# Low halves of weight chunks 3 to 13 formed by a negated copy on the scalar engine and an accumulating DMA, instead of a subtraction on the vector and GpSimd engines

A Trainium2 kernel in raw Bass, reviewed for correctness before it was run.

## The reference

~~~python
import numpy as np
import jax
import jax.numpy as jnp
def _softmax(x, axis=-1):
    return jax.nn.softmax(x, axis=axis)
def _gelu(x):
    return jax.nn.gelu(x, approximate=True)
def _silu(x):
    return jax.nn.silu(x)
def _sigmoid(x):
    return jax.nn.sigmoid(x)
def _layernorm(x, axis=-1, eps=1e-05):
    m = jnp.mean(x, axis=axis, keepdims=True)
    v = jnp.var(x, axis=axis, keepdims=True)
    return (x - m) / jnp.sqrt(v + eps)
def _scatter_add(tgt, idx, src, axis=0):
    return tgt.at[idx].add(src)
def _segment_sum(src, seg, n):
    return jax.ops.segment_sum(src, seg, n)
kernel_name = 'mk_seq_preln_d1_jaxref_r8_ccb9d7'
def setup_inputs(seed: int=0):
    np.random.seed(seed)
    _w = jnp.asarray
    def _L0_attn_setup():
        import jax, jax.numpy as jnp
        import numpy as np
        B, S, D = (2, 512, 256)
        H, HKV, DH = (16, 4, 128)
        CHUNK = 64
        GROUPS = H // HKV
        def _alibi_slopes(n_heads):
            i = jnp.arange(1, n_heads + 1, dtype=jnp.float32)
            return jnp.exp2(-8.0 * i / n_heads)
        def _rope(x):
            s, d = (x.shape[2], x.shape[3])
            inv_freq = 1.0 / 10000.0 ** (jnp.arange(0, d, 2, dtype=jnp.float32) / d)
            freqs = jnp.arange(s, dtype=jnp.float32)[:, None] * inv_freq[None, :]
            cos = jnp.concatenate([jnp.cos(freqs), jnp.cos(freqs)], axis=-1)
            sin = jnp.concatenate([jnp.sin(freqs), jnp.sin(freqs)], axis=-1)
            x1, x2 = (x[..., :d // 2], x[..., d // 2:])
            rot = jnp.concatenate([-x2, x1], axis=-1)
            return x * cos[None, None] + rot * sin[None, None]
        def _lightning_attn(q, k, v):
            b, h, s, dh = q.shape
            nc = s // CHUNK
            lam = _alibi_slopes(h)
            r = jnp.arange(CHUNK, dtype=jnp.float32)
            diff = r[:, None] - r[None, :]
            diag = jnp.where(diff >= 0, jnp.exp(-lam[:, None, None] * diff), 0.0)
            q_dec = jnp.exp(-lam[:, None] * (r + 1.0))
            k_dec = jnp.exp(-lam[:, None] * (CHUNK - 1.0 - r))
            blk = jnp.exp(-lam * CHUNK)
            qc = q.reshape(b, h, nc, CHUNK, dh).transpose(2, 0, 1, 3, 4)
            kc = k.reshape(b, h, nc, CHUNK, dh).transpose(2, 0, 1, 3, 4)
            vc = v.reshape(b, h, nc, CHUNK, dh).transpose(2, 0, 1, 3, 4)
            def step(kv, inp):
                qi, ki, vi = inp
                scores = jnp.einsum('bhid,bhjd->bhij', qi, ki) * diag[None]
                o_intra = jnp.einsum('bhij,bhje->bhie', scores, vi)
                o_inter = jnp.einsum('bhid,bhde->bhie', qi * q_dec[None, :, :, None], kv)
                kv = blk[None, :, None, None] * kv + jnp.einsum('bhjd,bhje->bhde', ki * k_dec[None, :, :, None], vi)
                return (kv, o_intra + o_inter)
            kv0 = jnp.zeros((b, h, dh, dh), q.dtype)
            _, o = jax.lax.scan(step, kv0, (qc, kc, vc))
            return o.transpose(1, 2, 0, 3, 4).reshape(b, h, s, dh)
        key = jax.random.key(seed)
        ks = jax.random.split(key, 5)
        sc = 0.02
        return {'x': jax.random.normal(ks[0], (B, S, D), jnp.float32), 'wq': jax.random.normal(ks[1], (H * DH, D), jnp.float32) * sc, 'wk': jax.random.normal(ks[2], (HKV * DH, D), jnp.float32) * sc, 'wv': jax.random.normal(ks[3], (HKV * DH, D), jnp.float32) * sc, 'wo': jax.random.normal(ks[4], (D, H * DH), jnp.float32) * sc}
    _L0_attn_in = _L0_attn_setup()
    def _L0_ffn_setup():
        import jax, jax.numpy as jnp
        import numpy as np
        B, S, D, H = (4, 256, 256, 1024)
        def fwht(x):
            orig_shape = x.shape
            n = orig_shape[-1]
            x = x.reshape(-1, n)
            h = 1
            while h < n:
                xb = x.reshape(-1, n // (2 * h), 2, h)
                a = xb[:, :, 0, :]
                b = xb[:, :, 1, :]
                x = jnp.stack([a + b, a - b], axis=2).reshape(-1, n)
                h *= 2
            scale = jnp.asarray(1.0 / np.sqrt(n), dtype=x.dtype)
            return (x * scale).reshape(orig_shape)
        key = jax.random.key(seed)
        kx, k1, k2, k3 = jax.random.split(key, 4)
        x = jax.random.normal(kx, (B, S, D), dtype=jnp.float32)
        W1 = jax.random.normal(k1, (H, D), dtype=jnp.float32) * (1.0 / np.sqrt(D))
        W2 = jax.random.normal(k2, (D, H), dtype=jnp.float32) * (1.0 / np.sqrt(H))
        W3 = jax.random.normal(k3, (H, D), dtype=jnp.float32) * (1.0 / np.sqrt(D))
        return {'x': x, 'W1': W1, 'W2': W2, 'W3': W3}
    _L0_ffn_in = _L0_ffn_setup()
    _d = {'L0_attn_x': _L0_attn_in['x'], 'L0_attn_wq': _L0_attn_in['wq'], 'L0_attn_wk': _L0_attn_in['wk'], 'L0_attn_wv': _L0_attn_in['wv'], 'L0_attn_wo': _L0_attn_in['wo'], 'L0_ffn_W1': _L0_ffn_in['W1'], 'L0_ffn_W2': _L0_ffn_in['W2'], 'L0_ffn_W3': _L0_ffn_in['W3']}
    _x0 = _d['L0_attn_x']
    _d['L0_attn_x'] = jax.random.normal(jax.random.fold_in(jax.random.key(seed), 1), (4, 256, 256), dtype=_x0.dtype)
    del _x0
    return _d
def reference(L0_attn_x, L0_attn_wq, L0_attn_wk, L0_attn_wv, L0_attn_wo, L0_ffn_W1, L0_ffn_W2, L0_ffn_W3):
    def _L0_attn_ref(x, wq, wk, wv, wo):
        import jax, jax.numpy as jnp
        import numpy as np
        B, S, D = (2, 512, 256)
        H, HKV, DH = (16, 4, 128)
        CHUNK = 64
        GROUPS = H // HKV
        def _alibi_slopes(n_heads):
            i = jnp.arange(1, n_heads + 1, dtype=jnp.float32)
            return jnp.exp2(-8.0 * i / n_heads)
        def _rope(x):
            s, d = (x.shape[2], x.shape[3])
            inv_freq = 1.0 / 10000.0 ** (jnp.arange(0, d, 2, dtype=jnp.float32) / d)
            freqs = jnp.arange(s, dtype=jnp.float32)[:, None] * inv_freq[None, :]
            cos = jnp.concatenate([jnp.cos(freqs), jnp.cos(freqs)], axis=-1)
            sin = jnp.concatenate([jnp.sin(freqs), jnp.sin(freqs)], axis=-1)
            x1, x2 = (x[..., :d // 2], x[..., d // 2:])
            rot = jnp.concatenate([-x2, x1], axis=-1)
            return x * cos[None, None] + rot * sin[None, None]
        def _lightning_attn(q, k, v):
            b, h, s, dh = q.shape
            nc = s // CHUNK
            lam = _alibi_slopes(h)
            r = jnp.arange(CHUNK, dtype=jnp.float32)
            diff = r[:, None] - r[None, :]
            diag = jnp.where(diff >= 0, jnp.exp(-lam[:, None, None] * diff), 0.0)
            q_dec = jnp.exp(-lam[:, None] * (r + 1.0))
            k_dec = jnp.exp(-lam[:, None] * (CHUNK - 1.0 - r))
            blk = jnp.exp(-lam * CHUNK)
            qc = q.reshape(b, h, nc, CHUNK, dh).transpose(2, 0, 1, 3, 4)
            kc = k.reshape(b, h, nc, CHUNK, dh).transpose(2, 0, 1, 3, 4)
            vc = v.reshape(b, h, nc, CHUNK, dh).transpose(2, 0, 1, 3, 4)
            def step(kv, inp):
                qi, ki, vi = inp
                scores = jnp.einsum('bhid,bhjd->bhij', qi, ki) * diag[None]
                o_intra = jnp.einsum('bhij,bhje->bhie', scores, vi)
                o_inter = jnp.einsum('bhid,bhde->bhie', qi * q_dec[None, :, :, None], kv)
                kv = blk[None, :, None, None] * kv + jnp.einsum('bhjd,bhje->bhde', ki * k_dec[None, :, :, None], vi)
                return (kv, o_intra + o_inter)
            kv0 = jnp.zeros((b, h, dh, dh), q.dtype)
            _, o = jax.lax.scan(step, kv0, (qc, kc, vc))
            return o.transpose(1, 2, 0, 3, 4).reshape(b, h, s, dh)
        b, s, _ = x.shape
        q = jnp.einsum('bsd,ed->bse', x, wq).reshape(b, s, H, DH).transpose(0, 2, 1, 3)
        k = jnp.einsum('bsd,ed->bse', x, wk).reshape(b, s, HKV, DH).transpose(0, 2, 1, 3)
        v = jnp.einsum('bsd,ed->bse', x, wv).reshape(b, s, HKV, DH).transpose(0, 2, 1, 3)
        q = _rope(q)
        k = _rope(k)
        k = jnp.repeat(k, GROUPS, axis=1)
        v = jnp.repeat(v, GROUPS, axis=1)
        o = _lightning_attn(q, k, v)
        o = o.transpose(0, 2, 1, 3).reshape(b, s, H * DH)
        return jnp.einsum('bse,de->bsd', o, wo)
    def _L0_ffn_ref(x, W1, W2, W3):
        import jax, jax.numpy as jnp
        import numpy as np
        B, S, D, H = (4, 256, 256, 1024)
        def fwht(x):
            orig_shape = x.shape
            n = orig_shape[-1]
            x = x.reshape(-1, n)
            h = 1
            while h < n:
                xb = x.reshape(-1, n // (2 * h), 2, h)
                a = xb[:, :, 0, :]
                b = xb[:, :, 1, :]
                x = jnp.stack([a + b, a - b], axis=2).reshape(-1, n)
                h *= 2
            scale = jnp.asarray(1.0 / np.sqrt(n), dtype=x.dtype)
            return (x * scale).reshape(orig_shape)
        up_gate = jnp.einsum('bsd,hd->bsh', x, W1)
        up_lin = jnp.einsum('bsd,hd->bsh', x, W3)
        hidden = jax.nn.silu(up_gate) * up_lin
        hidden = fwht(hidden)
        out = jnp.einsum('bsh,dh->bsd', hidden, W2)
        return out
    x = L0_attn_x
    x = x + _L0_attn_ref(_layernorm(x, axis=-1), L0_attn_wq, L0_attn_wk, L0_attn_wv, L0_attn_wo)
    x = x + _L0_ffn_ref(_layernorm(x, axis=-1), L0_ffn_W1, L0_ffn_W2, L0_ffn_W3)
    return x
_drawn_inputs = setup_inputs
def setup_inputs(seed=0):
    import zlib
    import numpy as np
    out = dict(_drawn_inputs(seed))
    spreads = {}
    factors = {}
    for name, (base, spread) in spreads.items():
        noise = np.random.default_rng([zlib.crc32(name.encode()), seed]).standard_normal(out[name].shape)
        drawn = base * np.exp(spread * noise) if base else spread * noise
        out[name] = jnp.asarray(drawn.astype(out[name].dtype))
    for name, factor in factors.items():
        out[name] = (out[name] * factor).astype(out[name].dtype)
    return out
~~~

## The kernel before

This version passed the check below.

Parts that the change does not touch are left out, as marked.

~~~python
from contextlib import ExitStack
import numpy as np
import concourse.bass as bass
from concourse import mybir
F32 = mybir.dt.float32
F32R = mybir.dt.float32r
ALU = mybir.AluOpType
ACT = mybir.ActivationFunctionType
P = 128
D = 256
KD = D // P
SEQ = 256
NSEQ = 4
HALVES = 2
TOK = NSEQ * SEQ // HALVES
BH = TOK // SEQ
TT = TOK // P
HEADS = 16
KVH = 4
PAIRS = HEADS // 2
PPG = PAIRS // KVH
HID = 1024
HT = HID // P
EPS = 1e-5
UNITS = HALVES * PAIRS
CH = 1024
AT_K, AT_V, AT_Q, AT_O = 0, CH, 2 * CH, 6 * CH
W_COLS = 10 * CH
AT_W2 = AT_K
AT_FF = AT_Q
CHUNKS = [("wv", 0, AT_V), ("wq", 0, AT_Q), ("wk", 0, AT_K), ("wq", 1, AT_Q + CH), ("wo", 0, AT_O),
          ("wq", 2, AT_Q + 2 * CH), ("wo", 1, AT_O + CH), ("wq", 3, AT_Q + 3 * CH), ("wo", 2, AT_O + 2 * CH),
          ("wo", 3, AT_O + 3 * CH),
          ("w1", 0, AT_FF), ("w3", 0, AT_FF + CH), ("w1", 1, AT_FF + 2 * CH), ("w3", 1, AT_FF + 3 * CH),
          ("w2", 0, AT_W2), ("w2", 1, AT_W2 + CH)]
CHUNK_NO = {(w, i): n for n, (w, i, _) in enumerate(CHUNKS)}
SLOTS = 3
FIRST_CHUNKS = 5
FIRST = ((2, 0, D), (1, 0, D), (1, D, 2 * D))
FIRST_OF = {n: at for n, _, at in FIRST}
WARM_FIRST, WARM_NEXT = 13, 1
LOW_ON_DVE = (0, 3, 5, 7)
START = [("X", 0, k) for k in range(KD)] + [("K", 0, 0), ("Q", 0, 0), ("Q", 0, 1), ("V", 0, 0), ("V", 0, 1), ("V", 0, 2), ("V", 0, 3), ("Q", 0, 2), ("Q", 0, 3)]
def queries(u):
    c, p = divmod(u + 2, PAIRS)
    return [("Q", c, 2 * p), ("Q", c, 2 * p + 1)] if u + 2 < UNITS else []
def key(u):
    c, p = divmod(u + 2, PAIRS)
    return [("K", c, p // PPG)] if u + 2 < UNITS and p % PPG == 0 else []
def values(u):
    return [("V", 1, t) for t in range(TT)] if u == PAIRS else []
def turned(u):
    c, p = divmod(u, PAIRS)
    return [("X", c + 1, k) for k in range(KD)] if p == PAIRS - 3 else []
def unit_chunk(u):
    if u < PAIRS:
        return FIRST_CHUNKS + u if FIRST_CHUNKS + u < CHUNK_NO[("w1", 0)] else None
    return {9: CHUNK_NO[("w1", 0)], 11: CHUNK_NO[("w3", 0)],
            12: CHUNK_NO[("w1", 1)], 13: CHUNK_NO[("w3", 1)]}.get(u)
LIN = START + [i for u in range(UNITS) for i in values(u)[:2] + queries(u) + values(u)[2:] + key(u) + turned(u)]
LIN_NO = {item: n for n, item in enumerate(LIN)}
ROPE = [i for i in LIN if i[0] in "KQ"]
ROPE_NO = {item: n for n, item in enumerate(ROPE)}
V_NO = {item: n for n, item in enumerate(i for i in LIN if i[0] == "V")}
X_NO = {item: n for n, item in enumerate(i for i in LIN if i[0] == "X")}
SUM_ON_DVE = (0, 1, 2, 3)
ROPE_LOW_ON_DVE = (0, 1, 2, 3)
S_FIRST0, S_SECOND, S_FIRST1 = range(3)
S_OF_SEQ = (S_FIRST0, S_FIRST1)
W2_TILES = 4
FIRST_UNIT = 4
def build(nc, x, wk, wv, wq, wo, w1, w3, w2, cos, sin, decay, ident, hadamard, out):
    dram = {"wk": wk, "wv": wv, "wq": wq, "wo": wo, "w1": w1, "w3": w3, "w2": w2}
    with ExitStack() as ctx:
        def sb(name, shape, dt=F32):
            return ctx.enter_context(nc.sbuf_tensor(name, shape, dt))
        def sem(name):
            return ctx.enter_context(nc.semaphore(name))
        w_hi = sb("w_hi", [P, W_COLS], F32R)
        w_lo = sb("w_lo", [P, W_COLS], F32R)
        w_raw = sb("w_raw", [P, SLOTS, CH])
        x_sb = sb("x_sb", [P, HALVES * TT, D])
        xn = sb("xn", [P, TT, D])
# ... lines 84 to 108 left out
        bank = [ctx.enter_context(nc.psum_tensor(f"bank{i}", [P, 512], F32)) for i in range(8)]
# ... lines 110 to 119 left out
        hid_hi = v_hid[:, :, :].rearrange("p a (h t) -> p (a h) t", t=TOK)
        hid_lo = q_hid[:, :, :].rearrange("p a (h t) -> p (a h) t", t=TOK)
        xn_flat = xn[:, :, :].rearrange("p t d -> p (t d)")
        x_loaded = [sem(f"x_loaded{i}") for i in range(NSEQ)]
        ident_loaded, tables_loaded = sem("ident_loaded"), sem("tables_loaded")
        first_loaded = [sem(f"first_loaded{i}") for i in range(len(FIRST))]
        first_hi, first_lo = sem("first_hi"), sem("first_lo")
        decay_loaded = [sem(f"decay_loaded{i}") for i in range(4)]
        had_loaded = sem("had_loaded")
        w_loaded = [sem(f"w_loaded{s}") for s in range(SLOTS)]
        stored, zeroed = sem("stored"), sem("zeroed")
        w_hi_done, had_done = sem("w_hi_done"), sem("had_done")
        w_lo_dve, w_lo_pool = sem("w_lo_dve"), sem("w_lo_pool")
        stats_done, mv_done, eps_done = sem("stats_done"), sem("mv_done"), sem("eps_done")
        half_set, rstd_done = sem("half_set"), sem("rstd_done")
        xn_dve, xn_act = sem("xn_dve"), sem("xn_act")
        shift_done = sem("shift_done")
        lin_full, lin_free = sem("lin_full"), sem("lin_free")
        x_hi_done, v_hi_done = sem("x_hi_done"), sem("v_hi_done")
        swapped, rope_parts = sem("swapped"), sem("rope_parts")
        rope_sum_dve, rope_sum_pool = sem("rope_sum_dve"), sem("rope_sum_pool")
        rope_lo_dve, rope_lo_pool = sem("rope_lo_dve"), sem("rope_lo_pool")
        rope_hi = sem("rope_hi")
        s_full, mask_done, p_hi_done = sem("s_full"), sem("mask_done"), sem("p_hi_done")
        p_lo_done = sem("p_lo_done")
        o_full, o_hi_done, o_lo_done = sem("o_full"), sem("o_hi_done"), sem("o_lo_done")
        y_full, x2_done = sem("y_full"), sem("x2_done")
        up_full, silu_done, hid_done = sem("up_full"), sem("silu_done"), sem("hid_done")
        hid_hi_done, hid_lo_done = sem("hid_hi_done"), sem("hid_lo_done")
        fly_done, w2_hi_done, w2_lo_done = sem("fly_done"), sem("w2_hi_done"), sem("w2_lo_done")
        t_full, t_hi_done, t_free = sem("t_full"), sem("t_hi_done"), sem("t_free")
        down_full, out_done = sem("down_full"), sem("out_done")
        block = ctx.enter_context(nc.Block())
        def wait_low_weights(engine, n):
            on_dve = sum(m <= n for m in LOW_ON_DVE)
            if n in LOW_ON_DVE:
                engine.wait_ge(w_lo_dve, on_dve)
            else:
                engine.wait_ge(w_lo_pool, n + 1 - on_dve)
        def wait_rope_sum(engine, r):
            on_dve = sum(m <= r for m in SUM_ON_DVE)
            if r in SUM_ON_DVE:
                engine.wait_ge(rope_sum_dve, on_dve)
            else:
                engine.wait_ge(rope_sum_pool, r + 1 - on_dve)
        def wait_rope_low(engine, r):
            on_dve = sum(m <= r for m in ROPE_LOW_ON_DVE)
            if r in ROPE_LOW_ON_DVE:
                engine.wait_ge(rope_lo_dve, on_dve)
            else:
                engine.wait_ge(rope_lo_pool, r + 1 - on_dve)
        def lin_bank(n):
            return bank[n] if n < len(bank) else bank[n % 2]
# ... lines 173 to 176 left out
            return q_hi[:, n // 2 % 2, n % 2, :], q_lo[:, n // 2 % 2, n % 2, :]
        def w2_part(w, m):
            return w[:, AT_W2 + m * 512:AT_W2 + (m + 1) * 512]
        def w2_tile(w, h):
            return w[:, AT_W2:AT_W2 + 2 * CH].rearrange("p (c a d) -> p c a d", c=2, a=HT)[:, :, h, :]
        @block.sync
        def _(sp):
            def load_first(i):
                n, a, b = FIRST[i]
                w, j, _ = CHUNKS[n]
                sp.dma_start(w_raw[:, n % SLOTS, a:b], dram[w][j][:, a:b]).then_inc(first_loaded[i], 16)
            def load_chunk(n):
                if n >= SLOTS:
                    wait_low_weights(sp, n - SLOTS)
                w, i, _ = CHUNKS[n]
                a = FIRST_OF.get(n, 0)
                sp.dma_start(w_raw[:, n % SLOTS, a:], dram[w][i][:, a:]).then_inc(w_loaded[n % SLOTS], 16)
            def load_x(i):
                sp.dma_start(x_sb[:, 2 * i:2 * i + 2, :], x[i]).then_inc(x_loaded[i], 16)
            def load_decay(i):
                sp.dma_start(decay_sb[:, 4 * i:4 * i + 4, :], decay[i]).then_inc(decay_loaded[i], 16)
            load_x(0)
            load_first(0)
            load_first(1)
            load_first(2)
            load_chunk(0)
            load_chunk(1)
            sp.dma_start(cos_sb[:], cos).then_inc(tables_loaded, 16)
            sp.dma_start(sin_sb[:], sin).then_inc(tables_loaded, 16)
            load_chunk(2)
            sp.wait_ge(first_lo, len(FIRST))
            load_chunk(3)
            load_decay(0)
# ... lines 210 to 215 left out
            load_decay(3)
            sp.dma_start(had_raw[:], hadamard).then_inc(had_loaded, 16)
            for n in range(6, len(CHUNKS)):
                load_chunk(n)
            for n in (0, 1, 2, 3, 4, 6):
                sp.wait_ge(out_done, n + 1)
                sp.dma_start(out[n], x_sb[:, n, :]).then_inc(stored, 16)
            sp.wait_ge(stored, 16 * HALVES * TT)
        @block.tensor
        def _(pe):
# ... lines 226 to 242 left out
            def turn_first(b):
                o = lin_bank(LIN_NO[("X", 0, b)])
                for t in (2 * b, 2 * b + 1):
# ... lines 246 to 249 left out
                    for k in range(KD):
                        at = k * SEQ + t % 2 * P
                        last = pe.transpose(o[:, at:at + P], xn[:, t, k * P:(k + 1) * P], ident_sb[:])
                last.then_inc(lin_full, 1)
            def warm(times):
# ... lines 255 to 258 left out
            def project(item):
# ... lines 260 to 264 left out
                else:
                    wait_low_weights(pe, CHUNK_NO[chunk])
                at = (AT_K if kind == "K" else AT_Q) + h * KD * P
                for k in range(KD):
                    pe.wait_ge(lin_free, LIN_NO[("X", c, k)] + 1)
                    a = slice(at + k * P, at + (k + 1) * P)
                    last = product(o[:], w_hi[:, a], w_lo[:, a], xt_hi[:, k, :], xt_lo[:, k, :],
                                   k == 0, k == KD - 1)
                last.then_inc(lin_full, 1)
            def project_part(item, b):
                kind, c, h = item
                o = lin_wait(item)
                pe.wait_ge(first_lo, 1 if kind == "K" else 2 + h)
                at = (AT_K if kind == "K" else AT_Q) + h * KD * P
                i = slice(b * SEQ, (b + 1) * SEQ)
                for k in range(KD):
                    pe.wait_ge(x_hi_done, b + 1)
                    a = slice(at + k * P, at + (k + 1) * P)
                    pe.matmul(o[:, i], w_hi[:, a], xt_hi[:, k, i], start=k == 0, stop=False)
                    pe.matmul(o[:, i], w_lo[:, a], xt_hi[:, k, i], start=False, stop=False)
                for k in range(KD):
                    pe.wait_ge(lin_free, LIN_NO[("X", 0, b)] + 1)
                    a = slice(at + k * P, at + (k + 1) * P)
                    last = pe.matmul(o[:, i], w_hi[:, a], xt_lo[:, k, i], start=False, stop=k == KD - 1)
                if b:
                    last.then_inc(lin_full, 1)
            def project_values(c, t):
# ... lines 292 to 294 left out
                for k in range(KD):
                    a, b = slice(t * P, (t + 1) * P), slice(AT_V + k * 512, AT_V + (k + 1) * 512)
                    last = product(o[:], xt_hi[:, k, a], xt_lo[:, k, a], w_hi[:, b], w_lo[:, b],
                                   k == 0, k == KD - 1)
                last.then_inc(lin_full, 1)
# ... lines 300 to 367 left out
            def transform(m):
# ... lines 369 to 376 left out
                pe.matmul(t_bank[m % 2][:], had[:], w2_part(w_hi, m), start=True, stop=False)
                pe.matmul(t_bank[m % 2][:], had[:], w2_part(w_lo, m), start=False, stop=True).then_inc(t_full, 1)
            def down(c, h, tiles):
                pe.wait_ge(hid_lo_done, c * HT + h + 1)
# ... lines 381 to 393 left out
            def fill(items):
                for item in items:
                    if item[0] == "X":
                        turn(*item[1:])
                    elif item[0] == "V":
                        project_values(*item[1:])
                    else:
# ... lines 401 to 451 left out
            attend(3, 0)
            for u in range(FIRST_UNIT, UNITS + 1):
                if u < UNITS:
                    scores(u, S_FIRST0)
# ... lines 456 to 495 left out
        def _(act):
            def high_first(i):
                n, a, b = FIRST[i]
                at = CHUNKS[n][2]
                act.wait_ge(first_loaded[i], 16)
                act.activation(w_hi[:, at + a:at + b], w_raw[:, n % SLOTS, a:b], ACT.Copy).then_inc(first_hi, 1)
            def high_weights(n):
                _, _, at = CHUNKS[n]
                a = FIRST_OF.get(n, 0)
                act.wait_ge(w_loaded[n % SLOTS], 16 * (n // SLOTS + 1))
                if n >= CHUNK_NO[("w1", 0)]:
                    i = (at - AT_Q) // CH
                    act.wait_ge(lin_full, LIN_NO[("Q", 1, 4 * i + 3)] + 1)
                act.activation(w_hi[:, at + a:at + CH], w_raw[:, n % SLOTS, a:], ACT.Copy).then_inc(w_hi_done, 1)
            def high_x(i, k):
                n = LIN_NO[("X", i, k)]
                act.wait_ge(lin_full, n + 1)
                act.activation(xt_hi[:, k, :], lin_bank(n)[:], ACT.Copy).then_inc(x_hi_done, 1)
            def high_x_first(b):
                n = LIN_NO[("X", 0, b)]
                act.wait_ge(lin_full, n + 1)
                act.activation(xt_hi[:, :, b * SEQ:(b + 1) * SEQ], lin_bank(n)[:].rearrange("p (k t) -> p k t", k=KD),
                               ACT.Copy).then_inc(x_hi_done, 1)
            def norm_apply(i, tiles):
                half = i % HALVES
                act.wait_ge(shift_done, i + 1)
                if i:
# ... lines 523 to 526 left out
            def high_v(c, t):
                n = LIN_NO[("V", c, t)]
                act.wait_ge(lin_full, n + 1)
                act.activation(v_hi[:, t, :, :].rearrange("p g e -> p (g e)"), lin_bank(n)[:],
                               ACT.Copy).then_inc(v_hi_done, 1)
            def swap(item):
                n, r = LIN_NO[item], ROPE_NO[item]
# ... lines 534 to 536 left out
                h = P // 2
                act.activation(rope_b[0:h, r % 2, :], lin_bank(n)[h:P], ACT.Copy)
                act.activation(rope_b[h:P, r % 2, :], lin_bank(n)[0:h], ACT.Copy).then_inc(swapped, 1)
            def high_rope(item):
                r = ROPE_NO[item]
                wait_rope_sum(act, r)
                act.activation(rope_dst(item)[0], qk[:, r % 2, :], ACT.Copy).then_inc(rope_hi, 1)
            def high_p(u, s):
                n = 3 * u + s
                act.wait_ge(mask_done, n + 1)
                if u:
                    act.wait_ge(o_full, 2 * u - (s == S_FIRST0))
                act.activation(p_hi[:, s, :], s_bank[s][:], ACT.Copy).then_inc(p_hi_done, 1)
            def high_o(u, b):
                act.wait_ge(o_full, 2 * u + b + 1)
                act.activation(o_hi[:, b, :, :].rearrange("p h t -> p (h t)"), o_bank[:],
                               ACT.Copy).then_inc(o_hi_done, 1)
            def silu(n):
                act.wait_ge(up_full, n + 1)
# ... lines 556 to 558 left out
            def high_hid(n):
                act.wait_ge(hid_done, n + 1)
                if n < 4:
                    act.wait_ge(o_full, 2 * UNITS - 1 + n // 2)
                act.activation(hid_hi[:, n % HT, :], rope_b[:, n % 2, :], ACT.Copy).then_inc(hid_hi_done, 1)
            def high_w2(dc):
                _, _, at = CHUNKS[CHUNK_NO[("w2", dc)]]
                act.wait_ge(fly_done, 3 * (dc + 1))
                act.activation(w_hi[:, at:at + CH], xn_flat, ACT.Copy).then_inc(w2_hi_done, 1)
            def high_t(m):
                act.wait_ge(t_full, m + 1)
                dst = w2_part(w_hi, m) if m < W2_TILES else xt_hi[:, m - W2_TILES, :]
                act.activation(dst, t_bank[m % 2][:], ACT.Copy).then_inc(t_hi_done, 1)
            def fill(*lists):
                for items in lists:
                    for item in items:
                        if item[0] == "X":
                            high_x(*item[1:])
                        elif item[0] == "V":
                            high_v(*item[1:])
                        else:
# ... lines 580 to 591 left out
            swap(("Q", 0, 0))
            high_rope(("K", 0, 0))
            swap(("Q", 0, 1))
            high_v(0, 0)
            high_v(0, 1)
            high_rope(("Q", 0, 0))
            high_v(0, 2)
            high_rope(("Q", 0, 1))
            high_v(0, 3)
            high_weights(2)
            swap(("Q", 0, 2))
            high_weights(3)
            high_weights(4)
            swap(("Q", 0, 3))
            high_rope(("Q", 0, 2))
            high_p(0, S_FIRST0)
            high_p(0, S_SECOND)
            swap(("Q", 0, 4))
            high_rope(("Q", 0, 3))
            swap(("Q", 0, 5))
            high_o(0, 0)
            high_p(0, S_FIRST1)
            high_weights(5)
            high_weights(6)
            high_rope(("Q", 0, 4))
            swap(("K", 0, 1))
            high_o(0, 1)
            high_p(1, S_FIRST0)
            high_rope(("Q", 0, 5))
            swap(("Q", 0, 6))
            high_p(1, S_SECOND)
            high_weights(7)
            high_rope(("K", 0, 1))
            swap(("Q", 0, 7))
            high_p(1, S_FIRST1)
            high_o(1, 0)
            high_rope(("Q", 0, 6))
            high_p(2, S_FIRST0)
            high_p(2, S_SECOND)
            high_o(1, 1)
            swap(("Q", 0, 8))
            high_rope(("Q", 0, 7))
            swap(("Q", 0, 9))
            high_p(2, S_FIRST1)
            high_o(2, 0)
            high_weights(8)
            high_rope(("Q", 0, 8))
            swap(("K", 0, 2))
            high_o(2, 1)
            high_p(3, S_FIRST0)
            high_rope(("Q", 0, 9))
            high_p(3, S_SECOND)
            high_rope(("K", 0, 2))
            swap(("Q", 0, 10))
            swap(("Q", 0, 11))
            high_o(3, 0)
            high_p(3, S_FIRST1)
            for u in range(FIRST_UNIT, UNITS):
                if u:
# ... lines 651 to 659 left out
                fill(values(u)[:2] + queries(u)[:1])
                for item in key(u - 1) if u else []:
                    high_rope(item)
                fill(queries(u)[1:])
                high_p(u, S_FIRST1)
                if u in (UNITS - 2, UNITS - 1):
                    silu(u - UNITS + 2)
                fill(values(u)[2:3])
                high_o(u, 0)
                fill(values(u)[3:])
                if unit_chunk(u) is not None:
                    high_weights(unit_chunk(u))
                if u % PAIRS == 4:
                    norm_apply(u // PAIRS + 1, range(TT))
            high_hid(0)
            high_hid(1)
            high_w2(0)
            silu(2)
            high_o(UNITS - 1, 1)
            high_hid(2)
            act.wait_ge(had_loaded, 16)
            act.activation(had[:], had_raw[:], ACT.Copy).then_inc(had_done, 1)
            silu(3)
            high_hid(3)
            high_w2(1)
# ... lines 685 to 700 left out
        def _(pool):
            def inverse_deviation(n, t):
                pool.wait_ge(eps_done, n + 1)
                pool.tensor_tensor(rstd[:, t], var_eps[:, t], minus_half[:, t], ALU.pow).then_inc(rstd_done, 1)
            def rope_add(item):
                r = ROPE_NO[item]
                pool.wait_ge(rope_parts, r + 1)
                if r >= 2:
                    wait_rope_low(pool, r - 2)
                pool.tensor_tensor(qk[:, r % 2, :], rope_a[:, r % 2, :], rope_b[:, r % 2, :],
                                   ALU.add).then_inc(rope_sum_pool, 1)
            def low_rope(item):
                r = ROPE_NO[item]
                hi, lo = rope_dst(item)
                pool.wait_ge(rope_hi, r + 1)
                pool.tensor_tensor(lo, qk[:, r % 2, :], hi.bitcast(F32), ALU.subtract).then_inc(rope_lo_pool, 1)
            def low_weights(n):
                _, _, at = CHUNKS[n]
                a = FIRST_OF.get(n, 0)
                pool.wait_ge(w_hi_done, n + 1)
                pool.tensor_tensor(w_lo[:, at + a:at + CH], w_raw[:, n % SLOTS, a:],
                                   w_hi[:, at + a:at + CH].bitcast(F32), ALU.subtract).then_inc(w_lo_pool, 1)
            def butterfly(dc, step):
                n = CHUNK_NO[("w2", dc)]
                if step:
                    pool.wait_ge(fly_done, 3 * dc + step)
                else:
                    pool.wait_ge(w_loaded[n % SLOTS], 16 * (n // SLOTS + 1))
                    if dc:
                        pool.wait_ge(w2_lo_done, dc)
                    else:
                        pool.wait_ge(lin_full, LIN_NO[("X", 2, KD - 1)] + 1)
                src, dst = w_raw[:, n % SLOTS, :], xn_flat
                if step == 1:
                    src, dst = dst, src
                s, d = (a.rearrange("p (m two r) -> p m two r", m=1 << step, two=2) for a in (src, dst))
                pool.tensor_tensor(d[:, :, 0, :], s[:, :, 0, :], s[:, :, 1, :], ALU.add)
                pool.tensor_tensor(d[:, :, 1, :], s[:, :, 0, :], s[:, :, 1, :], ALU.subtract).then_inc(fly_done, 1)
            pool.memset(minus_half[:], -0.5).then_inc(half_set, 1)
            pool.memset(o_hi[:, 0, :, :].bitcast(F32), 0.0).then_inc(zeroed, 1)
            pool.wait_ge(half_set, 1)
            inverse_deviation(0, slice(0, 2))
            inverse_deviation(1, slice(2, TT))
            low_weights(1)
            low_weights(2)
            rope_add(("Q", 0, 3))
            low_weights(4)
            low_rope(("Q", 0, 3))
            rope_add(("Q", 0, 4))
            rope_add(("Q", 0, 5))
            low_rope(("Q", 0, 4))
            rope_add(("K", 0, 1))
            low_rope(("Q", 0, 5))
            low_rope(("K", 0, 1))
            rope_add(("Q", 0, 6))
            low_weights(6)
            rope_add(("Q", 0, 7))
            low_rope(("Q", 0, 6))
            low_rope(("Q", 0, 7))
            rope_add(("Q", 0, 8))
            rope_add(("Q", 0, 9))
            low_rope(("Q", 0, 8))
            rope_add(("K", 0, 2))
            low_rope(("Q", 0, 9))
            low_rope(("K", 0, 2))
            inverse_deviation(2, slice(0, TT))
            rope_add(("Q", 0, 10))
            rope_add(("Q", 0, 11))
            low_weights(8)
            for u in range(FIRST_UNIT, UNITS):
                if u:
                    before = queries(u - 1)
                    for item in before[:1]:
                        low_rope(item)
                    if u % PAIRS == 3:
                        inverse_deviation(u // PAIRS + 2, slice(0, TT))
                    for item in key(u - 1):
                        rope_add(item)
                    for item in before[1:] + key(u - 1):
                        low_rope(item)
                for item in queries(u):
                    rope_add(item)
                if unit_chunk(u) is not None and unit_chunk(u) not in LOW_ON_DVE:
                    low_weights(unit_chunk(u))
                if u >= UNITS - 2:
                    for step in range(3):
                        butterfly(u - UNITS + 2, step)
            inverse_deviation(4, slice(0, TT))
        @block.vector
        def _(dve):
            def tile_stats(i, t):
                half = i % HALVES
                if i >= HALVES:
                    dve.wait_ge(x2_done, BH * half + t // 2 + 1)
                else:
                    dve.wait_ge(x_loaded[BH * half + t // 2], 16)
# ... lines 797 to 802 left out
            def add_eps(i, t):
                dve.wait_ge(mv_done, TT * i + t.stop)
                dve.tensor_scalar(var_eps[:, t], mean_var[:, t, 1], EPS, None, ALU.add).then_inc(eps_done, 1)
            def norm_variance(i):
                for t in range(TT):
# ... lines 808 to 825 left out
            def low_first(i):
                n, a, b = FIRST[i]
                at = CHUNKS[n][2]
                dve.wait_ge(first_hi, i + 1)
                dve.tensor_tensor(w_lo[:, at + a:at + b], w_raw[:, n % SLOTS, a:b],
                                  w_hi[:, at + a:at + b].bitcast(F32), ALU.subtract).then_inc(first_lo, 1)
            def low_weights(n):
                _, _, at = CHUNKS[n]
                dve.wait_ge(w_hi_done, n + 1)
                dve.tensor_tensor(w_lo[:, at:at + CH], w_raw[:, n % SLOTS, :], w_hi[:, at:at + CH].bitcast(F32),
                                  ALU.subtract).then_inc(w_lo_dve, 1)
            def low_x(i, k):
# ... lines 838 to 863 left out
            def rope_add(item):
# ... lines 865 to 868 left out
                dve.tensor_tensor(qk[:, r % 2, :], rope_a[:, r % 2, :], rope_b[:, r % 2, :],
                                  ALU.add).then_inc(rope_sum_dve, 1)
            def low_rope(item):
                r = ROPE_NO[item]
# ... lines 873 to 875 left out
            def mask(u, s):
                c, p = divmod(u, PAIRS)
                n = 3 * u + s
                dve.wait_ge(s_full, n + 1)
                if c == 0 and p % 2 == 0:
                    dve.wait_ge(decay_loaded[p // 2], 16)
                table = decay_sb[:, 2 * p:2 * p + 2, :]
# ... lines 883 to 897 left out
            def add_attention(c, b):
                dve.wait_ge(y_full, BH * c + b + 1)
                tiles = x_sb[:, c * TT + 2 * b:c * TT + 2 * b + 2, :]
                dve.tensor_tensor(tiles, y_bank[b][:].rearrange("p (t d) -> p t d", t=2), tiles,
                                  ALU.add).then_inc(x2_done, 1)
            def hidden(n):
                dve.wait_ge(silu_done, n + 1)
# ... lines 905 to 912 left out
            def low_w2(dc):
                _, _, at = CHUNKS[CHUNK_NO[("w2", dc)]]
                dve.wait_ge(w2_hi_done, dc + 1)
                dve.tensor_tensor(w_lo[:, at:at + CH], xn_flat, w_hi[:, at:at + CH].bitcast(F32),
                                  ALU.subtract).then_inc(w2_lo_done, 1)
            def low_t(m):
                dve.wait_ge(t_hi_done, m + 1)
                if m < W2_TILES:
                    dst, hi = w2_part(w_lo, m), w2_part(w_hi, m)
                else:
                    dst, hi = xt_lo[:, m - W2_TILES, :], xt_hi[:, m - W2_TILES, :]
                dve.tensor_tensor(dst, t_bank[m % 2][:], hi.bitcast(F32), ALU.subtract).then_inc(t_free, 1)
            def finish(n):
                dve.wait_ge(down_full, n + 1)
                dve.tensor_tensor(x_sb[:, n, :], down_bank[n % TT][:, 0:D], x_sb[:, n, :],
                                  ALU.add).then_inc(out_done, 1)
            def fill(*lists):
                for items in lists:
                    for item in items:
                        if item[0] == "X":
                            low_x(*item[1:])
                        elif item[0] == "V":
                            low_v(*item[1:])
                        else:
# ... lines 937 to 955 left out
            low_first(2)
            low_weights(0)
            dve.wait_ge(tables_loaded, 32)
            rotate(("K", 0, 0))
            rope_add(("K", 0, 0))
            rotate(("Q", 0, 0))
            low_rope(("K", 0, 0))
            rope_add(("Q", 0, 0))
            rotate(("Q", 0, 1))
            low_v(0, 0)
            rope_add(("Q", 0, 1))
            low_rope(("Q", 0, 0))
            low_v(0, 1)
            low_rope(("Q", 0, 1))
            low_v(0, 2)
            low_v(0, 3)
            mask(0, S_FIRST0)
            rotate(("Q", 0, 2))
            low_weights(3)
            rope_add(("Q", 0, 2))
            rotate(("Q", 0, 3))
            low_rope(("Q", 0, 2))
            mask(0, S_SECOND)
            mask(0, S_FIRST1)
            low_p(0, S_FIRST0)
            low_p(0, S_SECOND)
            tile_stats(1, 0)
            rotate(("Q", 0, 4))
            tile_mean(1, 0)
            low_o(0, 0)
            low_p(0, S_FIRST1)
            rotate(("Q", 0, 5))
            low_weights(5)
            mask(1, S_FIRST0)
            rotate(("K", 0, 1))
            low_o(0, 1)
            tile_stats(1, 1)
            mask(1, S_SECOND)
            mask(1, S_FIRST1)
            tile_stats(1, 2)
            low_p(1, S_FIRST0)
            tile_mean(1, 1)
            tile_mean(1, 2)
            low_p(1, S_SECOND)
            rotate(("Q", 0, 6))
# ... lines 1001 to 1004 left out
            mask(2, S_SECOND)
            mask(2, S_FIRST1)
            low_p(2, S_FIRST0)
            low_p(2, S_SECOND)
            low_o(1, 1)
            rotate(("Q", 0, 8))
            tile_stats(1, 3)
            rotate(("Q", 0, 9))
            low_p(2, S_FIRST1)
            low_o(2, 0)
            mask(3, S_FIRST0)
            rotate(("K", 0, 2))
            low_weights(7)
            mask(3, S_SECOND)
            low_p(3, S_FIRST0)
            low_o(2, 1)
            low_p(3, S_SECOND)
            mask(3, S_FIRST1)
            tile_mean(1, 3)
            rotate(("Q", 0, 10))
            add_eps(1, slice(0, TT))
            rotate(("Q", 0, 11))
            low_p(3, S_FIRST1)
            low_o(3, 0)
            norm_shift(1, slice(0, TT))
            for u in range(FIRST_UNIT, UNITS):
# ... lines 1031 to 1038 left out
                mask(u, S_FIRST1)
                if u == PAIRS + 1:
                    add_attention(0, 1)
                fill(values(u)[1:2] + queries(u))
                if u in (UNITS - 2, UNITS - 1):
                    hidden(u - UNITS + 2)
                fill(values(u)[2:3])
                low_o(u, 0)
                low_p(u, S_FIRST1)
                if u == PAIRS:
                    add_attention(0, 0)
                fill(values(u)[3:])
                if unit_chunk(u) in LOW_ON_DVE:
                    low_weights(unit_chunk(u))
                i, p = u // PAIRS + 1, u % PAIRS
                for t in ((0,), (1, 2), (3,))[p] if p < 3 else ():
                    tile_stats(i, t)
                if p == 2:
                    norm_variance(i)
                if p == 3:
                    norm_shift(i, slice(0, TT))
            low_hid(0)
            low_hid(1)
            low_w2(0)
            hidden(2)
            low_o(UNITS - 1, 1)
# ... lines 1065 to 1095 left out
def tables():
    f = np.float32
    inv_freq = f(1.0) / f(10000.0) ** (np.arange(0, P, 2, dtype=f) / f(P))
    angle = (np.arange(SEQ, dtype=f)[None, :] * inv_freq[:, None]).astype(f).astype(np.float64)
    cos = np.concatenate([np.cos(angle)] * 2).astype(f)
    sin = np.concatenate([-np.sin(angle), np.sin(angle)]).astype(f)
    lam = np.exp2(f(-8.0) * np.arange(1, HEADS + 1, dtype=f) / f(HEADS)).astype(np.float64)
    lag = np.arange(SEQ)[None, :] - np.arange(P)[:, None]
    decay = np.where(lag[:, None, :] >= 0, np.exp(-lam[None, :, None] * np.maximum(lag, 0)[:, None, :]), 0.0)
    decay = decay.astype(f).reshape(P, 4, 4, SEQ).transpose(1, 0, 2, 3)
    signs = np.array([[-1.0 if bin(i & j).count("1") % 2 else 1.0 for j in range(P)] for i in range(P)])
    return {"cos": cos, "sin": sin, "decay": decay, "ident": np.eye(P, dtype=f),
            "hadamard": (signs / np.sqrt(HID)).astype(f)}
def layouts(x, wq, wk, wv, wo, w1, w2, w3):
# ... lines 1110 to 1112 left out
    return {
        "x": x.reshape(NSEQ, 2, P, D).transpose(0, 2, 1, 3),
        "wk": stationary(wk),
        "wv": wv.reshape(1, KVH * P, KD, P).transpose(0, 3, 2, 1).reshape(1, P, CH),
        "wq": stationary(wq),
        "wo": wo.reshape(D, 4, 4, P).transpose(1, 3, 2, 0).reshape(4, P, CH),
        "w1": stationary(w1),
        "w3": stationary(w3),
        "w2": w2.reshape(2, P, HT, P).transpose(0, 3, 2, 1).reshape(2, P, CH),
    }
def kernel(L0_attn_x, L0_attn_wq, L0_attn_wk, L0_attn_wv, L0_attn_wo, L0_ffn_W1, L0_ffn_W2, L0_ffn_W3):
# ... lines 1124 to 1130 left out
    for name, a in laid.items():
        a = np.ascontiguousarray(a)
        arrays[f"in_{name}"] = a
        args[name] = nc.dram_tensor(f"in_{name}", a.shape, mybir.dt.from_np(a.dtype), kind="ExternalInput").ap()
    out = nc.dram_tensor("out", (HALVES * TT, P, D), F32, kind="ExternalOutput").ap()
# ... lines 1136 to 1139 left out
~~~

## The change

The kernel splits each weight chunk into a float32r high part and a low remainder. For chunks 3 to 13 the remainder is no longer subtracted on the vector or GpSimd engine. The scalar engine writes the negated high part into `w_lo`, and a DMA issued from GpSimd adds the original weights from DRAM on top. This relieves the two elementwise engines, and a raw slot can be reloaded as soon as the high part has been read.

~~~diff
--- before.py
+++ after.py
@@ -38,9 +38,10 @@
 FIRST_CHUNKS = 5
 FIRST = ((2, 0, D), (1, 0, D), (1, D, 2 * D))
 FIRST_OF = {n: at for n, _, at in FIRST}
 WARM_FIRST, WARM_NEXT = 13, 1
-LOW_ON_DVE = (0, 3, 5, 7)
+LOW_ON_DVE = (0,)
+ADDED = range(3, 14)
 START = [("X", 0, k) for k in range(KD)] + [("K", 0, 0), ("Q", 0, 0), ("Q", 0, 1), ("V", 0, 0), ("V", 0, 1), ("V", 0, 2), ("V", 0, 3), ("Q", 0, 2), ("Q", 0, 3)]
 def queries(u):
     c, p = divmod(u + 2, PAIRS)
     return [("Q", c, 2 * p), ("Q", c, 2 * p + 1)] if u + 2 < UNITS else []
@@ -128,8 +129,10 @@
         had_loaded = sem("had_loaded")
         w_loaded = [sem(f"w_loaded{s}") for s in range(SLOTS)]
         stored, zeroed = sem("stored"), sem("zeroed")
         w_hi_done, had_done = sem("w_hi_done"), sem("had_done")
+        w_minus = sem("w_minus")
+        w_added = {n: sem(f"w_added{n}") for n in ADDED}
         w_lo_dve, w_lo_pool = sem("w_lo_dve"), sem("w_lo_pool")
         stats_done, mv_done, eps_done = sem("stats_done"), sem("mv_done"), sem("eps_done")
         half_set, rstd_done = sem("half_set"), sem("rstd_done")
         xn_dve, xn_act = sem("xn_dve"), sem("xn_act")
@@ -151,9 +154,11 @@
         down_full, out_done = sem("down_full"), sem("out_done")
         block = ctx.enter_context(nc.Block())
         def wait_low_weights(engine, n):
             on_dve = sum(m <= n for m in LOW_ON_DVE)
-            if n in LOW_ON_DVE:
+            if n in ADDED:
+                engine.wait_ge(w_added[n], 16)
+            elif n in LOW_ON_DVE:
                 engine.wait_ge(w_lo_dve, on_dve)
             else:
                 engine.wait_ge(w_lo_pool, n + 1 - on_dve)
         def wait_rope_sum(engine, r):
@@ -185,9 +190,11 @@
                 n, a, b = FIRST[i]
                 w, j, _ = CHUNKS[n]
                 sp.dma_start(w_raw[:, n % SLOTS, a:b], dram[w][j][:, a:b]).then_inc(first_loaded[i], 16)
             def load_chunk(n):
-                if n >= SLOTS:
+                if n - SLOTS in ADDED:
+                    sp.wait_ge(w_hi_done, n - SLOTS + 1)
+                elif n >= SLOTS:
                     wait_low_weights(sp, n - SLOTS)
                 w, i, _ = CHUNKS[n]
                 a = FIRST_OF.get(n, 0)
                 sp.dma_start(w_raw[:, n % SLOTS, a:], dram[w][i][:, a:]).then_inc(w_loaded[n % SLOTS], 16)
@@ -506,8 +513,13 @@
                 if n >= CHUNK_NO[("w1", 0)]:
                     i = (at - AT_Q) // CH
                     act.wait_ge(lin_full, LIN_NO[("Q", 1, 4 * i + 3)] + 1)
                 act.activation(w_hi[:, at + a:at + CH], w_raw[:, n % SLOTS, a:], ACT.Copy).then_inc(w_hi_done, 1)
+            def minus_high(n):
+                _, _, at = CHUNKS[n]
+                act.wait_ge(w_hi_done, n + 1)
+                act.activation(w_lo[:, at:at + CH], w_hi[:, at:at + CH].bitcast(F32), ACT.Copy,
+                               scale=-1.0).then_inc(w_minus, 1)
             def high_x(i, k):
                 n = LIN_NO[("X", i, k)]
                 act.wait_ge(lin_full, n + 1)
                 act.activation(xt_hi[:, k, :], lin_bank(n)[:], ACT.Copy).then_inc(x_hi_done, 1)
@@ -600,9 +612,11 @@
             high_v(0, 3)
             high_weights(2)
             swap(("Q", 0, 2))
             high_weights(3)
+            minus_high(3)
             high_weights(4)
+            minus_high(4)
             swap(("Q", 0, 3))
             high_rope(("Q", 0, 2))
             high_p(0, S_FIRST0)
             high_p(0, S_SECOND)
@@ -611,17 +625,20 @@
             swap(("Q", 0, 5))
             high_o(0, 0)
             high_p(0, S_FIRST1)
             high_weights(5)
+            minus_high(5)
             high_weights(6)
+            minus_high(6)
             high_rope(("Q", 0, 4))
             swap(("K", 0, 1))
             high_o(0, 1)
             high_p(1, S_FIRST0)
             high_rope(("Q", 0, 5))
             swap(("Q", 0, 6))
             high_p(1, S_SECOND)
             high_weights(7)
+            minus_high(7)
             high_rope(("K", 0, 1))
             swap(("Q", 0, 7))
             high_p(1, S_FIRST1)
             high_o(1, 0)
@@ -634,8 +651,9 @@
             swap(("Q", 0, 9))
             high_p(2, S_FIRST1)
             high_o(2, 0)
             high_weights(8)
+            minus_high(8)
             high_rope(("Q", 0, 8))
             swap(("K", 0, 2))
             high_o(2, 1)
             high_p(3, S_FIRST0)
@@ -668,8 +686,9 @@
                 high_o(u, 0)
                 fill(values(u)[3:])
                 if unit_chunk(u) is not None:
                     high_weights(unit_chunk(u))
+                    minus_high(unit_chunk(u))
                 if u % PAIRS == 4:
                     norm_apply(u // PAIRS + 1, range(TT))
             high_hid(0)
             high_hid(1)
@@ -719,8 +738,12 @@
                 a = FIRST_OF.get(n, 0)
                 pool.wait_ge(w_hi_done, n + 1)
                 pool.tensor_tensor(w_lo[:, at + a:at + CH], w_raw[:, n % SLOTS, a:],
                                    w_hi[:, at + a:at + CH].bitcast(F32), ALU.subtract).then_inc(w_lo_pool, 1)
+            def add_weights(n):
+                w, j, at = CHUNKS[n]
+                pool.wait_ge(w_minus, n - ADDED.start + 1)
+                pool.dma_start(w_lo[:, at:at + CH], dram[w][j], accum_op=ALU.add).then_inc(w_added[n], 16)
             def butterfly(dc, step):
                 n = CHUNK_NO[("w2", dc)]
                 if step:
                     pool.wait_ge(fly_done, 3 * dc + step)
@@ -742,32 +765,35 @@
             inverse_deviation(0, slice(0, 2))
             inverse_deviation(1, slice(2, TT))
             low_weights(1)
             low_weights(2)
+            add_weights(3)
+            add_weights(4)
             rope_add(("Q", 0, 3))
-            low_weights(4)
             low_rope(("Q", 0, 3))
+            add_weights(5)
             rope_add(("Q", 0, 4))
             rope_add(("Q", 0, 5))
             low_rope(("Q", 0, 4))
             rope_add(("K", 0, 1))
             low_rope(("Q", 0, 5))
             low_rope(("K", 0, 1))
             rope_add(("Q", 0, 6))
-            low_weights(6)
+            add_weights(6)
             rope_add(("Q", 0, 7))
             low_rope(("Q", 0, 6))
             low_rope(("Q", 0, 7))
             rope_add(("Q", 0, 8))
+            add_weights(7)
             rope_add(("Q", 0, 9))
             low_rope(("Q", 0, 8))
             rope_add(("K", 0, 2))
             low_rope(("Q", 0, 9))
             low_rope(("K", 0, 2))
             inverse_deviation(2, slice(0, TT))
             rope_add(("Q", 0, 10))
             rope_add(("Q", 0, 11))
-            low_weights(8)
+            add_weights(8)
             for u in range(FIRST_UNIT, UNITS):
                 if u:
                     before = queries(u - 1)
                     for item in before[:1]:
@@ -779,10 +805,10 @@
                     for item in before[1:] + key(u - 1):
                         low_rope(item)
                 for item in queries(u):
                     rope_add(item)
-                if unit_chunk(u) is not None and unit_chunk(u) not in LOW_ON_DVE:
-                    low_weights(unit_chunk(u))
+                if unit_chunk(u - 1) is not None and u > FIRST_UNIT:
+                    add_weights(unit_chunk(u - 1))
                 if u >= UNITS - 2:
                     for step in range(3):
                         butterfly(u - UNITS + 2, step)
             inverse_deviation(4, slice(0, TT))
@@ -970,9 +996,8 @@
             low_v(0, 2)
             low_v(0, 3)
             mask(0, S_FIRST0)
             rotate(("Q", 0, 2))
-            low_weights(3)
             rope_add(("Q", 0, 2))
             rotate(("Q", 0, 3))
             low_rope(("Q", 0, 2))
             mask(0, S_SECOND)
@@ -984,9 +1009,8 @@
             tile_mean(1, 0)
             low_o(0, 0)
             low_p(0, S_FIRST1)
             rotate(("Q", 0, 5))
-            low_weights(5)
             mask(1, S_FIRST0)
             rotate(("K", 0, 1))
             low_o(0, 1)
             tile_stats(1, 1)
@@ -1013,9 +1037,8 @@
             low_p(2, S_FIRST1)
             low_o(2, 0)
             mask(3, S_FIRST0)
             rotate(("K", 0, 2))
-            low_weights(7)
             mask(3, S_SECOND)
             low_p(3, S_FIRST0)
             low_o(2, 1)
             low_p(3, S_SECOND)
@@ -1047,10 +1070,8 @@
                 low_p(u, S_FIRST1)
                 if u == PAIRS:
                     add_attention(0, 0)
                 fill(values(u)[3:])
-                if unit_chunk(u) in LOW_ON_DVE:
-                    low_weights(unit_chunk(u))
                 i, p = u // PAIRS + 1, u % PAIRS
                 for t in ((0,), (1, 2), (3,))[p] if p < 3 else ():
                     tile_stats(i, t)
                 if p == 2:
~~~

## The check

The check is the build for the chip, then a run in the instruction-level simulator with its race detector on. The run must end, and the outputs must be finite and agree with the reference within bounds. The ways it can end:

A. it passes
B. a data race: two accesses to the same memory (SBUF, PSUM or DRAM) that nothing orders, a PSUM bank conflict among them
C. a semaphore race: a wait that different increments can meet, or an increment or clear that is not ordered with a wait and can change what the wait sees
D. deadlock or hang: instructions wait on each other for ever, whether the build finds the cycle, the simulator stops, or the run times out
E. NaN or inf turns up in an output or on the way
F. wrong values: finite, but they differ from the reference by more than the check allows
G. a read of memory that was never written or still holds another tile's data, or an access out of bounds
H. the build refuses the kernel: no space, an operand or instruction that the hardware rules do not allow, or a check of the builder such as low-precision accumulation
I. the chip stops the program with an error

## The review, before the run

**`w_raw` slots.** For chunks in `ADDED` the only reader left is `high_weights` on the scalar engine, because the DMA reads DRAM again. `sp.wait_ge(w_hi_done, n - SLOTS + 1)` covers that reader. `w_hi_done` rises once per chunk, in chunk order, on one engine. Loads 3, 4 and 5 still wait for chunks 0, 1 and 2. With `LOW_ON_DVE = (0,)` those waits are `w_lo_dve >= 1`, `w_lo_pool >= 1` and `w_lo_pool >= 2`. The producers are one vector `low_weights(0)` and GpSimd `low_weights(1)` and `(2)`, so the counts match. Chunk 14 waits for 12 high parts (chunk 11, same slot) and chunk 15 for 13 (chunk 12, same slot). Safe.

**`w_lo`, from negation to accumulate.** `minus_high` waits for its own `w_hi_done`, so the same-engine read after write is ordered. The add waits `w_minus >= n - 2`. The scalar order is 3, 4, 5, 6, 7, 8, then 9 at u=4, 10 at u=9, 11 at u=11, 12 at u=12 and 13 at u=13, giving counts 1 to 11. GpSimd adds 3 to 8 before its loop, then 9, 10, 11, 12 and 13 at u=5, 10, 12, 13 and 14. `u > FIRST_UNIT` prevents a second add of chunk 8. Every chunk gets one negation and one add.

**`w_lo`, reuse of the wq columns.** Chunks 10 to 13 overwrite columns that the query projections read. `high_weights` waits for `lin_full` of `("Q", 1, 4 * i + 3)`, and `minus_high` follows on the same engine. The tensor engine has finished both halves by then, and its earlier wait on `w_added` also orders the old DMA. Safe.

**DMA semaphores.** Each added chunk has its own semaphore, which rises by 16 once. No two transfers in flight can fill one wait. The twelve new semaphores should fit the budget.

**Deadlock.** The riskiest early waits are adds 3 and 4, now ahead of `rope_add(("Q", 0, 3))`. The scalar engine reaches `minus_high(4)` before `swap(("Q", 0, 3))`, which that rope add needed anyway, so no new cycle appears. Add 5 precedes `rope_add(("Q", 0, 4))`. The scalar prefix to `minus_high(5)` needs `swap(("Q", 0, 5))`, which needs the sum with r=4, already issued by GpSimd. It also needs `high_o(0, 0)` and the unit 0 masks, and none of these needs the sum of Q4. Later adds wait on negations from an earlier point in the scalar order. The first FFN chunks are added by u=12, before the FFN turn of x at u=13.

**Cumulative waits.** `w_lo_pool` used to imply all earlier GpSimd chunks. `w_added[11]` counts only chunk 11's add. If the FFN up product, in lines not shown, waits only for the `w3` chunk, the `w1` read would not wait on its own chunk's semaphore. The visible `project` waits for its own chunk by name.

**Legality and numerics.** The destination is F32R and the source is F32. The Trainium skill, "DMA: Bandwidth & Descriptors", says a float32r destination always casts, and that both cast and accumulate belong to GpSimd-issued DMAs. The issuing engine is right. The page does not say that the two combine in one transfer. This line deserves the least trust: `pool.dma_start(w_lo[:, at:at + CH], dram[w][j], accum_op=ALU.add)`. If the sum is formed in fp32, `w - w_hi` is the old remainder. If the source were rounded to float32r before the add, the remainder would collapse to about zero and the correction would be lost.

**Shapes and initialisation.** Both sides are [128, 1024] with contiguous 4 KiB rows, one element named once. `minus_high` writes the full range first, so the accumulate reads no unwritten bytes. Chunks with a `FIRST` part are 1 and 2, outside `ADDED`. Copy with `scale=-1.0` negates exactly, and the result is already float32r.

Chances: A 0.60, B 0.08, C 0.02, D 0.05, E 0.01, F 0.08, G 0.02, H 0.13, I 0.01.

Forecast: A

## The result

The version passed the check. It also gave the right result on a Trainium2 chip.

## Why

The riskiest line is `pool.dma_start(w_lo[:, at:at + CH], dram[w][j], accum_op=ALU.add)`. The build took it, and the outputs agreed with the reference in the simulator and on a chip. An accumulate into an F32R destination, issued from GpSimd, is therefore legal here. By the code the sum is `-w_hi + w`, the remainder that the removed `ALU.subtract` formed, as far as the transfer keeps its bits.

An accumulating DMA reads its destination and writes it later, so no other access may touch those bytes meanwhile. Two waits close the window where the reader waits for its own chunk.

- **In front.** `pool.wait_ge(w_minus, n - ADDED.start + 1)` holds the DMA until the negated copy has finished. `w_minus` counts in chunk order, and the scalar engine runs `minus_high` for 3 to 13 in that order. Chunk 3 waits for 1 and chunk 13 for 11. Two negations in swapped order would let one add start on columns not yet negated.
- **Behind.** `engine.wait_ge(w_added[n], 16)` holds a reader that goes through `wait_low_weights`, as `project` on the tensor engine does, until the full increment. Each chunk has a semaphore of its own. With one shared count, early completions of one transfer could have filled the wait for another.

Inside the scalar engine, `act.wait_ge(w_hi_done, n + 1)` in `minus_high` stands between the copy that writes `w_hi` and the one that reads it. Without it, only program order would separate the two.

Each chunk must be added exactly once. GpSimd adds 3 to 8 before its loop. Inside it, `unit_chunk(u - 1)` gives 9 at u=5, 10 at u=10, 11 at u=12, 12 at u=13 and 13 at u=14. At u=4 the expression gives 8, which `u > FIRST_UNIT` rejects. Without that guard chunk 8 would be added twice, and its low part could become about `2w - w_hi` instead of `w - w_hi`.

The raw slots are freed earlier than before. `sp.wait_ge(w_hi_done, n - SLOTS + 1)` covers the one reader left, `high_weights`, because `minus_high` reads `w_hi` and the DMA reads `dram[w][j]`, not `w_raw`. For chunks 0 to 2 a subtraction still reads the slot, and the `elif` keeps the old wait. The counts there are `w_lo_dve` 1, `w_lo_pool` 1 and `w_lo_pool` 2, which the remaining calls of `low_weights` supply.

Chunks 10 to 13 reuse the wq columns. `high_weights` waits for `LIN_NO[("Q", 1, 4 * i + 3)] + 1`, the last projection that reads those columns, and `minus_high` follows on the same engine. The new first writer of `w_lo` is thus behind the last reader too.

Adds 3 and 4 now stand before `rope_add(("Q", 0, 3))` on GpSimd. That rope add needs the rotated parts of Q3, and on the scalar engine `minus_high(4)` comes before `swap(("Q", 0, 3))`. The new wait is for something earlier on the scalar engine than what the rope add needs, so it closes no cycle. Add 5 waits for `minus_high(5)`, which stands after `swap(("Q", 0, 5))`. That item is r=6. By the two-slot `rope_b` it should need the sum of r=4, and GpSimd issues that, `rope_add(("Q", 0, 3))`, before add 5.

Two things are not settled. The order of work on the tensor engine, and the waits before its reads of `w1`, `w3` and `wo`, lie partly in lines left out; the pass with the race detector on is the evidence that they hold. The bounds of the check are not shown, so the pass does not prove that the full remainder survives the DMA: high parts alone were not run.

## On a chip

A simulator pass leaves open whether the chip's accumulating DMA with an F32R destination does the same arithmetic as the model, and whether nothing touches the bytes between its read and its write. The Trainium skill's "DMA: Bandwidth & Descriptors" states that accumulate and cast are both GpSimd-issued and that nothing holds the bytes in between, but not that the two combine. The run on Trainium2 gave the right result, which is evidence on both points for this kernel, within the bounds of the check, and not a proof.

## The review in hindsight

The forecast was right. The deciding step was to follow `w_lo` through its writers and readers with numbers: "giving counts 1 to 11" against "9, 10, 11, 12 and 13 at u=5, 10, 12, 13 and 14", with the guard that "prevents a second add of chunk 8". That settled the order and the number of the negations and adds as far as the printed code shows them.

The deadlock step held as well. It traced what the scalar engine needs in order to reach `minus_high(4)` and `minus_high(5)`; for the later adds it gave only a general statement.

The review put its least trust in the accumulate into F32R and split that doubt between H and F. The build and the chip run answered the legality; how much of the remainder is kept stayed open, as the review said. One item was left softer than it had to be: "The twelve new semaphores should fit the budget". Counting the semaphores made by the printed `sem(...)` calls gives fewer than a hundred, against 256 per NeuronCore.

## What to carry to other kernels

When a subtraction becomes a negated copy plus an accumulating DMA, check both ends of the DMA: a wait on the write that seeds the destination, and before any reader a wait that shows the transfer complete, such as a full count of 16 on a semaphore of its own. Count the calls per chunk across prologue and loop, since a second add changes the value. Before freeing the source buffer earlier, check that the DMA reads its data from elsewhere and that the new wait covers every reader that is left. For each wait added to an engine, check whether what it waits for stands, on its own engine, before something the next instruction already needed; where it does not, trace what that engine needs in order to get there.
